# A change to a kernel

A Trainium2 kernel in raw Bass for eight cores. Each change is traced through the code before it is run; then its result is given, and at the end why.

## The inputs

From the reference program:

~~~python
kernel_name = 'mk_adj_preln_d2_adj_r2_88e37d'
~~~

The reference program's inputs, by name, type and shape, before any split over the cores:

~~~text
x: float32 [2048, 256]
adj: int32 [2048, 2048]
nodemask: int32 [2048]
L0_gnn_W: float32 [256, 256]
L0_gnn_attn: float32 [512, 1]
L1_gnn_h_target: float32 [2048, 256]
L1_gnn_ln1_scale: float32 [256]
L1_gnn_ln1_bias: float32 [256]
L1_gnn_Wq: float32 [256, 256]
L1_gnn_bq: float32 [256]
L1_gnn_Wk: float32 [256, 256]
L1_gnn_bk: float32 [256]
L1_gnn_Wv: float32 [256, 256]
L1_gnn_bv: float32 [256]
L1_gnn_Wo: float32 [256, 256]
L1_gnn_bo: float32 [256]
L1_gnn_ln2_scale: float32 [256]
L1_gnn_ln2_bias: float32 [256]
L1_gnn_W1: float32 [256, 1024]
L1_gnn_W2: float32 [1024, 256]
~~~

## The kernel

This version passes the check below. Parts that the changes do not touch are left out, as marked.

~~~python
from contextlib import ExitStack
import concourse.bass as bass
from concourse import mybir
ALU = mybir.AluOpType
ACT = mybir.ActivationFunctionType
AX = mybir.AxisListType
F32 = mybir.dt.float32
F32R = mybir.dt.float32r
BF16 = mybir.dt.bfloat16
I32 = mybir.dt.int32
CORES = 8
P = 128
N = 2048
D = 256
KC = D // P
NT = N // P
HEADS = 8
HD = D // HEADS
HID = 4 * D
MC = HID // P
ROWS = N // CORES
TT = ROWS // P
BANK = 512
EPS = 1e-5
ALPHA = 0.2
# ... lines 26 to 32 stand in the diff
PROJECT_STEP, COPY_STEP = {5: 2, 6: 4, 7: 6}, {5: 4, 6: 7, 7: 9}
WIDTH = [256, 512, 512, 512, 256]
START = [sum(WIDTH[:b]) for b in range(len(WIDTH))]
NB = len(WIDTH)
TILES = [w // P for w in WIDTH]
TILE0 = [s // P for s in START]
# ... lines 39 to 49 left out
RING = 6
KEY_EARLY = START[-2]
HALF = N // 2
CH = 4
BLK = NT // CH
UNITS = HEADS * TT
KEY_SLOT = [2, 3, 4, 5, 6, 7, 0, 1]
# ... lines 57 to 63 stand in the diff
    ctx = ExitStack()
    with ctx:
        def sb(name, shape, dt=F32, scope=ctx):
            return scope.enter_context(nc.sbuf_tensor(name, shape, dt))
        def ps(name, shape):
            return ctx.enter_context(nc.psum_tensor(name, shape, F32))
        def sem(name):
            return ctx.enter_context(nc.semaphore(name))
        def sems(names):
            return [sem(n) for n in names.split()]
        key_dram = nc.dram_tensor("key_split", (2, D, N), F32).ap()
        query_dram = nc.dram_tensor("query_split", (2, D, ROWS), F32).ap()
        ident, ones = sb("ident", [P, P]), sb("ones", [P, P])
# ... lines 77 to 79 left out
        node_i, node = sb("node_i", [P, NT], I32), sb("node", [P, NT])
        targets, own_x = sb("targets", [P, TT, D]), sb("own_x", [P, TT, D])
        stats, mv, rstd = sb("stats", [P, NT, 6]), sb("mv", [P, NT, 2]), sb("rstd", [P, NT])
        tstats, tmv, trstd = sb("tstats", [P, TT, 6]), sb("tmv", [P, TT, 2]), sb("trstd", [P, TT])
        least = sb("least", [P, 4, 2])
        recip = sb("recip", [P, TT, HEADS])
# ... lines 86 to 92 stand in the diff
        score_early = ExitStack()
        score_rows = sb("score_rows", [2, N], scope=score_early)
        score_early.close()
# ... lines 96 to 98 left out
        rowA, rowB = sb("rowA", [P, 2, BANK], scope=graph), sb("rowB", [P, 2, BANK], scope=graph)
        score = sb("score", [P, RING, BANK], scope=graph)
# ... lines 101 to 105 left out
        last_key_a, last_key_b = sb("last_key_a", [P, KC, D], F32R, graph), sb("last_key_b", [P, KC, D + 2], F32R, graph)
# ... lines 107 to 122 left out
        hsT, last_hsT = sb("hsT", [P, KC, BANK], scope=row_early), sb("last_hsT", [P, KC, WIDTH[-1]], scope=row_early)
        row_early.close()
        rows_b, last_rows_b = sb("rows_b", [P, KC, BANK], F32R, graph), sb("last_rows_b", [P, KC, WIDTH[-1]], F32R, graph)
        key_masked = sb("key_masked", [P, KC, BANK], scope=graph)
        key_whole = sb("key_whole", [P, KC, BANK], scope=graph)
        key_a, key_b = sb("key_a", [P, KC, BANK], F32R, graph), sb("key_b", [P, KC, BANK], F32R, graph)
# ... lines 129 to 135 stand in the diff
        weight_whole.close()
        wk_b, wv_b = sb("wk_b", [P, KC, D], F32R, graph), sb("wv_b", [P, KC, D], F32R, graph)
        node_row = sb("node_row", [P, N], BF16, graph)
        w12 = sb("w12", [P, KC, 2], scope=graph)
        s12, rank = sb("s12", [P, NT, 2], scope=graph), sb("rank", [P, NT], scope=graph)
        s2_steep, s2_flat = sb("s2_steep", [P, NT], scope=graph), sb("s2_flat", [P, NT], scope=graph)
        length2, inv_length, bound4, inv_bound4 = (sb(n, [P, 1], scope=graph) for n in ("length2", "inv_length", "bound4", "inv_bound4"))
        square = sb("square", [P, KC], scope=graph)
# ... lines 144 to 153 left out
        post, summed, contextTT, final = (sb(n, [P, TT, D], scope=ffn) for n in ("post", "summed", "contextTT", "final"))
        whole = ExitStack()
        w1, w2 = sb("w1", [P, KC, HID], scope=whole), sb("w2", [P, MC, D], scope=whole)
        whole.close()
        w1_b, w2_b = sb("w1_b", [P, KC, HID], F32R, ffn), sb("w2_b", [P, MC, D], F32R, ffn)
        w1_a, w2_a = sb("w1_a", [P, KC, HID], F32R, ffn), sb("w2_a", [P, MC, D], F32R, ffn)
        hidden_a, hidden_b = (sb(n, [P, MC, ROWS], F32R, ffn) for n in ("hidden_a", "hidden_b"))
        post_a, post_b = (sb(n, [P, KC, ROWS], F32R, ffn) for n in ("post_a", "post_b"))
# ... lines 162 to 177 stand in the diff
        x_in = [sem(f"x_in{g}") for g in range(NT // XG)]
        w0_in, node_in, adj_own_in, small_in, x_block_in, late_in, ffn_in = sems(
            "w0_in node_in adj_own_in small_in x_block_in late_in ffn_in")
        adj_loaded = [[sem(f"adj_loaded{b}_{q}") for q in range(QUARTERS)] for b in range(NB)]
        key_out, query_out, query_stacked, stored = sems("key_out query_out query_stacked stored")
        key_stacked = [sem(f"key_stacked{h}") for h in range(HEADS)]
        ident_zeroed, ident_made, ones_made, node_made, node_row_made, bq_scaled, masked = sems(
            "ident_zeroed ident_made ones_made node_made node_row_made bq_scaled masked")
        A_weights, A_stats, A_aggr, A_var, A_root, A_normed, A_turned, A_hT, A_scored, A_rowed, A_columned, A_scores, A_square, A_length, A_length2, A_inverse, A_bound, A_proj, A_hproj, A_hacc, A_hsum, A_hsummed = sems(
            "A_weights A_stats A_aggr A_var A_root A_normed A_turned A_hT A_scored A_rowed A_columned A_scores A_square A_length A_length2 A_inverse A_bound A_proj A_hproj A_hacc A_hsum A_hsummed")
        B_best, B_bestT, B_col, B_rows, B_rowcopied = sems("B_best B_bestT B_col B_rows B_rowcopied")
# ... lines 189 to 201 stand in the diff
        CHAIN = 7
        def after(eng, s, value):
            if value > 0:
                eng.wait_ge(s, value)
        def at_step(steps, j):
            return [i for i, step in enumerate(steps) if step == j]
        def tiles_before(b):
            return TILE0[b]
# ... lines 210 to 214 left out
        def wait_adj(eng, b, j):
            eng.wait_ge(adj_loaded[b][j // JQ], 16)
# ... lines 217 to 222 left out
        def row_parts_of(b):
            return (last_rows_a, last_rows_b) if b == NB - 1 else (rows_a, rows_b)
        def key_part_rows(b):
# ... lines 226 to 251 stand in the diff
        def _(sp):
            def load_adj(b, quarters=range(QUARTERS)):
                w = WIDTH[b]
                for q in quarters:
                    if b >= 2:
                        masked_before = ((q + 1) * JQ * w - ADJ_AT[b - 2]) // WIDTH[b - 2]
                        after(sp, B_prob, (b - 2) * NT + min(NT, max(masked_before, 0)))
# ... lines 259 to 261 left out
            def load_x(b):
                if b >= 2:
                    sp.wait_ge(E_relu, tiles_before(b))
                sp.dma_start(x_block[:, 0:TILES[b], :], x[START[b]:START[b] + WIDTH[b], :].rearrange("(t p) d -> p t d", p=P)).then_inc(x_block_in, 16)
# ... lines 266 to 268 left out
            for i in range(2):
                sp.dma_start(att[:, i, :], attn0[i * D:(i + 1) * D, :].rearrange("d o -> o d").broadcast_to([P, D])).then_inc(w0_in, 16)
            for g in range(1, NT // XG):
                sp.dma_start(x_in_rows[:, XG * g:XG * (g + 1), :], xv[g]).then_inc(x_in[g], 16)
            sp.dma_start(node_row_i[:], nodemask.rearrange("(a n) -> a n", a=1).broadcast_to([P, N])).then_inc(node_in, 16)
            load_adj(0)
            load_adj(1)
            sp.dma_start(own_x[:], x[0:ROWS, :].rearrange("(t p) d -> p t d", p=P)).then_inc(small_in, 16)
            for dst, w in ((wk, Wk), (wv, Wv), (wq, Wq)):
                sp.dma_start(dst[:], w.rearrange("(c p) n -> p c n", p=P)).then_inc(small_in, 16)
            for dst, v in ((ln1s, ln1_scale), (ln1b, ln1_bias), (bvr, bv)):
                sp.dma_start(dst[:], v.rearrange("(a d) -> a d", a=1).broadcast_to([P, D])).then_inc(small_in, 16)
            with nc.allow_non_contiguous_dma(reason="a few thousand single values, once"):
                for dst, v in ((bq_col, bq), (bk_col, bk), (ln1s_col, ln1_scale), (ln1b_col, ln1_bias), (node_i, nodemask)):
                    sp.dma_start(dst[:], v.rearrange("(c p) -> p c", p=P)).then_inc(small_in, 16)
            sp.wait_ge(A_normed, NT)
            sp.wait_ge(A_turned, PAIRS)
            sp.wait_ge(A_weights, 2 * KC)
            sp.dma_start(target_rows[:], h_target.rearrange("(t p) d -> p t d", p=P)).then_inc(small_in, 16)
            def pass_queries():
                sp.wait_ge(Q_parts, 1)
                for part, src in enumerate((query_a, query_b)):
                    sp.dma_start(query_dram[part].rearrange("(c p) n -> p c n", p=P), src[:].bitcast(F32)).then_inc(query_out, 16)
            def stack_queries():
# ... lines 293 to 298 stand in the diff
                for part, src in enumerate(key_part_rows(b)):
                    sp.dma_start(key_dram[part, m * P:(m + 1) * P, START[b]:START[b] + w], src[:, m, 0:w].bitcast(F32)).then_inc(key_out, 16)
            def stack_early(b, h):
                w = WIDTH[b]
                part_a, part_b = key_part_rows(b)
                sp.wait_ge(E_key_parts, b * KC + 1)
                for r, src in enumerate((part_a, part_b, part_a, part_b)):
                    sp.dma_start(key_stack[r * HD:(r + 1) * HD, KEY_SLOT[h], START[b]:START[b] + w].bitcast(F32),
                                 src[h * HD:(h + 1) * HD, 0, 0:w].bitcast(F32)).then_inc(key_stacked[h], 16)
            def stack_keys(h, lo, hi):
                for r, part in enumerate((0, 1, 0, 1)):
                    sp.dma_start(key_stack[r * HD:(r + 1) * HD, KEY_SLOT[h], lo:hi].bitcast(F32),
                                 key_dram[part, h * HD:(h + 1) * HD, lo:hi]).then_inc(key_stacked[h], 16)
            for b in range(NB):
# ... lines 313 to 315 left out
                    for m in range(KC):
                        store_keys(b - 2, m)
                if b + 2 < NB:
# ... lines 319 to 324 stand in the diff
            sp.wait_ge(B_prob, (NB - 1) * NT)
            sp.dma_start(adj_in[:, 1, OWN_AT:].rearrange("p (t n) -> p t n", t=TT), adj_own.rearrange("(t p) n -> p t n", p=P)).then_inc(adj_own_in, 16)
# ... lines 327 to 333 stand in the diff
            for h in range(1, EARLY_HEADS):
                for b in (NB - 2, NB - 1):
                    stack_early(b, h)
            for b, m in ((NB - 2, 1), (NB - 1, 0), (NB - 1, 1)):
                store_keys(b, m)
            sp.wait_ge(key_out, NB * KC * 32)
            for h in range(EARLY_HEADS, HEADS):
# ... lines 341 to 351 stand in the diff
            for t in range(TT):
                sp.wait_ge(D_out, t + 1)
                sp.dma_start(out[t * P:(t + 1) * P, :], final[:, t, :]).then_inc(stored, 16)
            sp.wait_ge(stored, TT * 16)
        @block.gpsimd
        def _(pool):
            pool.memset(ident[:], 0.0).then_inc(ident_zeroed, 1)
# ... lines 359 to 366 left out
            for g in range(NT // XG):
                at = slice(g * XG, (g + 1) * XG)
                pool.wait_ge(A_var, g + 1)
                pool.tensor_tensor(rstd[:, at], mv[:, at, 1:2].rearrange("p k o -> p (k o)"), minus_half[:, 0:XG], ALU.pow).then_inc(A_root, 1)
# ... lines 371 to 374 left out
            pool.tensor_tensor(hacc[:], hproj[:, 0, :], hproj[:, 1, :], ALU.add).then_inc(A_hacc, 1)
            for t in range(2, NT):
                pool.wait_ge(A_hproj, t // 2 + 1)
                pool.wait_ge(A_hacc, t - 1)
                pool.tensor_tensor(hacc[:], hacc[:], hproj[:, t, :], ALU.add).then_inc(A_hacc, 1)
            pool.wait_ge(small_in, SMALL)
# ... lines 381 to 387 stand in the diff
                pool.wait_ge(Q_var, 1)
                pool.tensor_tensor(trstd[:], tmv[:, :, 1:2].rearrange("p k o -> p (k o)"), minus_half[:, 0:TT], ALU.pow).then_inc(Q_root, 1)
                pool.wait_ge(Q_normed, TT)
                wide = [P, TT, D]
                for n, (row, op) in enumerate(((ln1s, ALU.mult), (ln1b, ALU.add))):
                    after(pool, Q_affine, n)
                    pool.tensor_tensor(target_rows[:], target_rows[:], row[:].rearrange("p (o d) -> p o d", o=1).broadcast_to(wide), op).then_inc(Q_affine, 1)
                pool.wait_ge(Q_affine, 2)
                pool.tensor_tensor(targets[:], target_rows[:], node[:, 0:TT].rearrange("p (t o) -> p t o", o=1).broadcast_to(wide), ALU.mult).then_inc(Q_affine, 1)
            def query_parts():
                pool.wait_ge(Q_whole, 2 * KC)
                pool.tensor_tensor(flat(query_b[:]), flat(target_rows[:]), flat(query_a[:]).bitcast(F32), ALU.subtract).then_inc(Q_parts, 1)
            def less_one_own():
                b = 0
                n = TILES[b]
                pool.tensor_tensor(own_x[:, 0:n, :], own_x[:, 0:n, :], minus_one[:].rearrange("p (a o) -> p a o", o=1).broadcast_to([P, n, D]), ALU.add).then_inc(E_less, 1)
            def residual(b):
# ... lines 405 to 407 left out
                pool.wait_ge(E_straight, tiles_before(b) + n)
                pool.tensor_tensor(rows[:, 0:n, :], rows[:, 0:n, :], straight[:, 0:n, :], ALU.add).then_inc(E_joined, 1)
            def variance(b):
                n, done = TILES[b], 5 * b
                pool.wait_ge(E_square, tiles_before(b) + n)
                pool.tensor_scalar(q_less_mean[:, 0:n], q_sum[:, 0:n], -1.0 / D, None, ALU.mult).then_inc(E_pool_var, 1)
                pool.tensor_scalar(q_squares[:, 0:n], q_squares[:, 0:n], 1.0 / D, None, ALU.mult).then_inc(E_pool_var, 1)
                pool.wait_ge(E_pool_var, done + 2)
                pool.tensor_tensor(q_mean2[:, 0:n], q_less_mean[:, 0:n], q_less_mean[:, 0:n], ALU.mult).then_inc(E_pool_var, 1)
                pool.wait_ge(E_pool_var, done + 3)
                pool.tensor_tensor(q_squares[:, 0:n], q_squares[:, 0:n], q_mean2[:, 0:n], ALU.subtract).then_inc(E_pool_var, 1)
                pool.wait_ge(E_var, b + 1)
                pool.wait_ge(E_pool_var, done + 4)
                pool.tensor_tensor(q_squares[:, 0:n], q_squares[:, 0:n], bmv[:, 0, 0:n, 1:2].rearrange("p k o -> p (k o)"), ALU.add).then_inc(E_pool_var, 1)
                pool.wait_ge(E_pool_var, done + 5)
            def root(b):
# ... lines 424 to 432 left out
                pool.tensor_tensor(brstd[:, 0:n], brstd[:, 0:n], node[:, TILE0[b]:TILE0[b] + n], ALU.mult).then_inc(E_node_root, 1)
                if b < NORM_BY_DVE:
                    pool.wait_ge(E_node_root, b + 1)
                    pool.tensor_tensor(bshift[:, 0:n], q_less_mean[:, 0:n], brstd[:, 0:n], ALU.mult).then_inc(E_shift, 1)
            def key_parts(b):
                w = WIDTH[b]
# ... lines 439 to 450 stand in the diff
                pool.wait_ge(Q_proj, 1)
                for i, (whole, part_a, part_b) in enumerate(((wk, wk_a, wk_b), (wv, wv_a, wv_b))):
                    pool.tensor_scalar(part_a[:], whole[:], 1.0, None, ALU.mult).then_inc(weight_parts_made, 1)
                    pool.wait_ge(weight_parts_made, 2 * i + 1)
                    pool.tensor_tensor(part_b[:], whole[:], part_a[:].bitcast(F32), ALU.subtract).then_inc(weight_parts_made, 1)
            def row_parts(b):
                w = WIDTH[b]
                for c in range(KC):
                    pool.wait_ge(E_hsT, b * KC + c + 1)
                    pool.wait_ge(E_row_whole, b * KC + c + 1)
                    pool.tensor_tensor(rows_b[:, c, 0:w], hsT[:, c, 0:w], rows_a[:, c, 0:w].bitcast(F32), ALU.subtract).then_inc(E_row_parts, 1)
            less_one_own()
            queries()
            for b in range(NB - 1):
# ... lines 465 to 467 left out
                if b == 0:
                    query_parts()
                    key_value_weights()
# ... lines 471 to 483 stand in the diff
                pool.wait_ge(late_in, LATE)
                pool.tensor_tensor(shift_masked[:], bor[:].rearrange("p (o d) -> p o d", o=1).broadcast_to(wide), own_node, ALU.mult).then_inc(D_base, 1)
                pool.wait_ge(D_base, 1)
                pool.tensor_tensor(targets[:], targets[:], shift_masked[:], ALU.add).then_inc(D_base, 1)
                pool.wait_ge(D_base, 2)
                pool.tensor_tensor(shift_masked[:], ln2b[:].rearrange("p (o d) -> p o d", o=1).broadcast_to(wide), own_node, ALU.mult).then_inc(D_base, 1)
            def weight_parts(piece):
                here = slice(piece % 4 * (KC * HID // 4), (piece % 4 + 1) * (KC * HID // 4))
                whole, part_a, part_b = (w[:].rearrange("p c n -> p (c n)")[:, here] for w in ((w1, w1_a, w1_b), (w2, w2_a, w2_b))[piece // 4])
                pool.wait_ge(ffn_in, 32)
                pool.wait_ge(C_qk, 2 * TT * (3 + piece // 4))
# ... lines 495 to 509 stand in the diff
                pool.wait_ge(D_root, 2 * t + 1)
                pool.tensor_tensor(trstd[:, t:t + 1], trstd[:, t:t + 1], node[:, t:t + 1], ALU.mult).then_inc(D_root, 1)
            for t in range(TT):
                pool.wait_ge(D_post, t + 1)
                pool.tensor_tensor(own_x[:, t, :], own_x[:, t, :], post[:, t, :], ALU.add).then_inc(D_total, 1)
        @block.tensor
        def _(pe):
            def turn(dst, src):
# ... lines 518 to 520 left out
            def turn_pair(p):
                for t in (2 * p, 2 * p + 1):
                    pe.wait_ge(A_normed, t + 1)
# ... lines 524 to 543 left out
            def project_pair(p):
# ... lines 545 to 549 left out
                last.then_inc(A_proj, 1)
# ... lines 551 to 561 left out
            def weigh(b, j):
# ... lines 563 to 566 left out
                for k in range(TILES[b]):
                    if j == 0:
                        after(pe, E_weighed, min(tiles_before(b), tiles_before(b - 1) + k + 1) if b else 0)
                    last = pe.matmul(acc(k), score[:, n % RING, k * P:(k + 1) * P], hproj[:, j, :], start=(j == 0), stop=(j == NT - 1))
                last.then_inc(B_sum, 1)
            def keep_warm(products):
                for _ in range(products):
                    pe.matmul(pq[:, 1, 0:D], ident[:], ident[:, 0:1].broadcast_to([P, D]), start=True, stop=True)
# ... lines 575 to 581 stand in the diff
                    for k in range(n):
                        last = turn(pt[:, c, k * P:(k + 1) * P], bent[:, k, c * P:(c + 1) * P])
                last.then_inc(E_turned, 1)
            def project_keys(b, m):
# ... lines 586 to 591 left out
                for i, (weight, rows) in enumerate(products):
                    if rows is part_b:
                        pe.wait_ge(E_row_parts, (b + 1) * KC)
                    for c in range(KC):
                        last = pe.matmul(pa[:, m, 0:w], weight[:, c, m * P:(m + 1) * P], rows[:, c, 0:w],
                                         start=(i == 0 and c == 0), stop=(i == len(products) - 1 and c == KC - 1))
                last.then_inc(E_keyT, 1)
            def project_values(b, k):
                part_a, part_b = row_parts_of(b)
# ... lines 601 to 607 stand in the diff
                        last = pe.matmul(pt[:, k // 2, k % 2 * D:(k % 2 + 1) * D], rows[:, c, k * P:(k + 1) * P], weight[:, c, :],
                                         start=(i == 0 and c == 0), stop=(i == len(products) - 1 and c == KC - 1))
                last.then_inc(E_val, 1)
# ... lines 611 to 686 left out
            for b in (NB - 2, NB - 1):
                turn_block(b)
                keep_warm(6 if b == NB - 2 else 2)
                for m in range(KC):
                    pe.wait_ge(E_key_masked, (b - 1) * KC + m + 1)
                    project_keys(b, m)
                if b == NB - 2:
                    keep_warm(1)
            for b in (NB - 2, NB - 1):
                for k in range(TILES[b]):
# ... lines 697 to 711 stand in the diff
            for n in C_STEPS:
                uq, ua = n + 4, n + 1
                for half in range(2):
                    for c in (2 * half, 2 * half + 1):
                        u, cu, _ = chunk(n, c)
                        if real(u):
                            if cu % 2 == 0:
# ... lines 719 to 737 stand in the diff
                            pe.wait_ge(key_stacked[h], KEY_DMAS[h] * 16)
                        after(pe, C_least, uq * 2 + half - 1)
                        for k in range(2):
                            at = half * HALF + k * BANK
# ... lines 742 to 754 stand in the diff
            for t in range(TT):
                pe.wait_ge(D_copied, t + 1)
                for c in range(KC):
                    last = pe.matmul(pq[:, t, BANK:BANK + D], contextTT[:, t, c * P:(c + 1) * P], wo[:, c, :],
# ... lines 759 to 761 left out
            for t in range(TT):
                pe.wait_ge(D_post, t + 1)
                for c in range(KC):
                    last = turn(pq[:, t, c * P:(c + 1) * P], post[:, t, c * P:(c + 1) * P])
# ... lines 766 to 773 stand in the diff
                for i, (weight, rows) in enumerate(products):
                    if m == 0 and rows is post_b:
                        pe.wait_ge(D_post_parts, TT)
                    for c in range(KC):
                        last = pe.matmul(pt[:, m % 2, 0:ROWS], weight[:, c, m * P:(m + 1) * P], rows[:, c, :],
                                         start=(i == 0 and c == 0), stop=(i == len(products) - 1 and c == KC - 1))
                last.then_inc(D_hidden, 1)
            pe.wait_ge(C_unscaled, UNITS)
# ... lines 782 to 790 left out
        def _(act):
            def copy_rows(b):
                act.wait_ge(B_rows, b + 1)
                for i, row in enumerate((rowA, rowB)):
                    act.copy(row[:, b % 2, 0:WIDTH[b]], pa[:, i, 0:WIDTH[b]]).then_inc(B_rowcopied, 1)
            def copy_score_rows(g):
                act.wait_ge(A_scored, g + 1)
                act.copy(score_rows[:, g * BANK:(g + 1) * BANK], pq[0:2, 0, g % 2 * BANK:(g % 2 + 1) * BANK]).then_inc(A_rowed, 1)
            def copy_pair(p):
                act.wait_ge(A_proj, p + 1)
# ... lines 801 to 829 left out
            def square_centred(b, k):
                act.wait_ge(E_relu, tiles_before(b) + k + 1)
                act.activation(straight[:, k, :], bent[:, k, :], ACT.Square, accum_out=q_squares[:, k:k + 1]).then_inc(E_square, 1)
            def norm(b, k):
                act.wait_ge(E_shift, b + 1)
                act.activation(bent[:, k, :], bent[:, k, :], ACT.Identity, bias=bshift[:, k:k + 1], scale=brstd[:, k:k + 1]).then_inc(E_normed, 1)
            def scale_turned(b, c):
# ... lines 837 to 843 left out
                act.activation(row_parts_of(b)[0][:, c, 0:w], pt[:, c, 0:w], ACT.Identity, bias=ln1b_col[:, c:c + 1], scale=ln1s_col[:, c:c + 1]).then_inc(E_hsT, 1)
                if b not in ROWS_BY_DVE:
                    act.activation(rows_turned(b)[:, c, 0:w], pt[:, c, 0:w], ACT.Identity, bias=ln1b_col[:, c:c + 1], scale=ln1s_col[:, c:c + 1]).then_inc(E_row_whole, 1)
            def shift_keys(b, m):
                w = WIDTH[b]
                act.wait_ge(E_key_masked, b * KC + m + 1)
                if b < NB - 1:
                    after(act, key_out, b * KC * 32)
                part_a = act.activation(key_part_rows(b)[0][:, m, 0:w], key_masked[:, m, 0:w], ACT.Identity, bias=bk_col[:, m:m + 1], scale=1.0)
                if b == NB - 1:
                    part_a.then_inc(E_key, 1)
                else:
                    act.activation(key_whole[:, m, 0:w], key_masked[:, m, 0:w], ACT.Identity, bias=bk_col[:, m:m + 1], scale=1.0).then_inc(E_key, 1)
            def copy_values(b, k):
# ... lines 858 to 869 stand in the diff
                for j in range(NT):
                    n = b * NT + j
                    act.wait_ge(B_score, n + 1)
                    here = score[:, n % RING, 0:WIDTH[b]]
                    act.activation(here, here, ACT.Exp, bias=s2_flat[:, j:j + 1], scale=1.0).then_inc(B_exp, 1)
# ... lines 875 to 901 left out
                    if b == 1 and j == 0:
                        act.wait_ge(A_hsum, 1)
                        act.copy(hsum[:], pa[:, 1, 0:D + 1]).then_inc(A_hsummed, 1)
                    if b == 1 and j == A_QT:
                        act.wait_ge(Q_turned, 1)
                        act.copy(flat(targetT[:]), pa[:, 0, :]).then_inc(Q_copied, 1)
                    if b == 1 and j == A_QP:
                        act.wait_ge(Q_proj, 1)
                        act.wait_ge(bq_scaled, 1)
                        for m in range(KC):
                            for dst in (flat(query_a[:]), flat(target_rows[:])):
                                act.activation(dst[:, m * ROWS:(m + 1) * ROWS], pa[:, 1, m * ROWS:(m + 1) * ROWS], ACT.Identity,
                                               bias=bq_col[:, m:m + 1], scale=-QSCALE).then_inc(Q_whole, 1)
# ... lines 915 to 927 left out
            for b in (last - 1, last):
                for k in range(TILES[b]):
# ... lines 930 to 959 stand in the diff
                exponentiate(1)
            for t in range(TT):
                act.wait_ge(D_turned, t + 1)
                act.copy(contextTT[:, t, :], pq[:, t, 0:D]).then_inc(D_copied, 1)
            for t in range(TT):
                act.wait_ge(D_postT, t + 1)
                act.copy(post_a[:, :, t * P:(t + 1) * P], pq[:, t, 0:D].rearrange("p (c n) -> p c n", n=P)).then_inc(D_postcopied, 1)
            for m in range(MC):
                act.wait_ge(D_hidden, m + 1)
                act.activation(hiddenT[:, m, :], pt[:, m % 2, 0:ROWS], ACT.Gelu_apprx_tanh).then_inc(D_gelu, 1)
        @block.vector
        def _(dve):
            def x_stats(g):
# ... lines 973 to 979 left out
                at = slice(g * XG, (g + 1) * XG)
                dve.tensor_scalar(mv[:, at, 1:2], mv[:, at, 1:2], EPS, None, ALU.add).then_inc(A_var, 1)
# ... lines 982 to 999 left out
            def take_scores(g):
                at = slice(g * XG, (g + 1) * XG)
# ... lines 1002 to 1010 left out
            def find_best(b, j):
                here, src = best[:, 0:WIDTH[b]], adj_tile(b, j)
# ... lines 1013 to 1051 left out
            def mask_probs(b, j):
                n = b * NT + j
                here = score[:, n % RING, 0:WIDTH[b]]
# ... lines 1055 to 1118 left out
            def mask_own(t):
# ... lines 1120 to 1122 left out
                src = adj_in[:, 1, OWN_AT + t * N:OWN_AT + (t + 1) * N]
# ... lines 1124 to 1214 left out
            dve.tensor_tensor(x_block[:, 0:n, :], x_block[:, 0:n, :], straight[:, 0:n, :], ALU.add).then_inc(E_joined, 1)
# ... lines 1216 to 1232 left out
            def mask_and_least(u, half):
                if real(u):
                    if u == 3 and half == 0:
                        dve.wait_ge(key_out, NB * KC * 32)
                    dve.wait_ge(C_qk, u * 2 + half + 1)
                    if half:
                        dve.wait_ge(C_least, u * 2 + 1)
                    at = slice(half * HALF, (half + 1) * HALF)
# ... lines 1241 to 1268 stand in the diff
            for t in range(TT):
                dve.wait_ge(D_attn, t + 1)
                dve.scalar_tensor_tensor(out=summed[:, t, :], in0=pq[:, t, BANK:BANK + D], scalar=node[:, t:t + 1], in1=targets[:, t, :], op0=ALU.mult, op1=ALU.add).then_inc(D_step, 1)
# ... lines 1272 to 1276 left out
                dve.tensor_scalar(tmv[:, t, 1:2], tmv[:, t, 1:2], EPS, None, ALU.add).then_inc(D_var, 1)
                dve.scalar_tensor_tensor(out=summed[:, t, :], in0=summed[:, t, :], scalar=tmv[:, t, 0:1], in1=ln2s[:], op0=ALU.subtract, op1=ALU.mult).then_inc(D_step, 1)
            for t in range(TT):
                dve.wait_ge(D_root, 2 * (t + 1))
                dve.wait_ge(D_step, 4 * (t + 1))
                dve.scalar_tensor_tensor(out=post[:, t, :], in0=summed[:, t, :], scalar=trstd[:, t:t + 1], in1=shift_masked[:, t, :], op0=ALU.mult, op1=ALU.add).then_inc(D_post, 1)
            for t in range(TT):
                dve.wait_ge(D_postcopied, t + 1)
                here = slice(t * P, (t + 1) * P)
                dve.tensor_tensor(post_b[:, :, here], pq[:, t, 0:D].rearrange("p (c n) -> p c n", n=P), post_a[:, :, here].bitcast(F32), ALU.subtract).then_inc(D_post_parts, 1)
            for m in range(MC):
                dve.wait_ge(D_gelu, m + 1)
                dve.tensor_scalar(hidden_a[:, m, :], hiddenT[:, m, :], 1.0, None, ALU.mult).then_inc(D_hidden_parts, 1)
                dve.wait_ge(D_hidden_parts, 2 * m + 1)
                dve.tensor_tensor(hidden_b[:, m, :], hiddenT[:, m, :], hidden_a[:, m, :].bitcast(F32), ALU.subtract).then_inc(D_hidden_parts, 1)
            for t in range(TT):
                dve.wait_ge(D_total, t + 1)
                dve.wait_ge(D_ff, t + 1)
                dve.tensor_tensor(final[:, t, :], own_x[:, t, :], pa[:, t, 0:D], ALU.add).then_inc(D_out, 1)
# ... lines 1296 to 1305 left out
    for core in range(CORES):
# ... lines 1307 to 1319 left out
~~~

## The check

Each version is built for the chip and then run in the instruction-level simulator with its race detector on. The run must end, and the outputs must be finite and agree with the reference within bounds. A version can fail by a data race, a semaphore race, a deadlock, NaN or inf, wrong values, a read of memory that it has not written, or a refusal by the build. The simulator fills memory that was never written with NaN and refuses most reads of bytes that still belong to an earlier tile. The race detector takes semaphore waits and drains, with what follows from them, as order. Queue order serves between TensorE's matmuls and transposes, except in the row-tile case below; on another engine it does not order a compute instruction's write after an earlier compute instruction's read, whatever the distance. It also counts as data races, when nothing orders them, two engines on one PSUM bank and 32-partition quadrant, reads included; two matmuls from different row tiles of one tiling mode into one bank and quadrant; and two Pool instructions in which different Q7 cores both read or both write the same 16 partitions, the cores being counted from each operand's start partition. A wait on an engine's compute instruction covers its earlier compute instructions. Most reads of SBUF or PSUM bytes last written under another tensor's name are refused, padding included.

## Change 1, to the kernel above

~~~diff
--- before.py
+++ after.py
@@ -26,7 +26,8 @@
 MASKED = float(2 ** 100)
 HIGHEST = 3.0e38
 QSCALE = HD ** -0.5
-VW = 2 * HD + 1
+VW = HD + 1
+SECOND = 64
 XG = 4
 PAIRS = NT // 2
 PROJECT_IN, PROJECT_BEST, PROJECT_ROWS, PROJECT_LAST = [[], [], [], [], [], [0, 1]], [], [2], [3, 4]
@@ -57,7 +58,6 @@
 EARLY_HEADS = 2
 OWN_SLOT = HEADS - TT
 OWN_AT = NT * BANK - TT * N
-WEIGHT_PIECES = {5: (0,), 7: (1, 2), 9: (3, 4), 11: (5, 6), 13: (7,)}
 KEY_DMAS = [12 if h < EARLY_HEADS else 4 for h in range(HEADS)]
 def build(nc, x, adj_turned, adj_own, nodemask, W0, attn0, h_target, ln1_scale, ln1_bias, Wq, bq, Wk, bk, Wv, bv, Wo, bo,
           ln2_scale, ln2_bias, W1, W2, out):
@@ -86,7 +86,12 @@
         early = ExitStack()
         x_in_rows, hT = sb("x_in_rows", [P, NT, D], scope=early), sb("hT", [P, KC, N], scope=early)
         early.close()
-        value = sb("value", [P, NT, HEADS, VW], F32R)
+        value = sb("value", [P, NT, HEADS, VW])
+        query_stack = sb("query_stack", [P, HEADS, ROWS], F32R)
+        wo, shift_masked = sb("wo", [P, KC, D]), sb("shift_masked", [P, TT, D])
+        ln2s, ln2b, bor = (sb(n, [P, D]) for n in ("ln2s", "ln2b", "bor"))
+        unscaled = sb("unscaled", [P, TT, HEADS, VW])
+        halves = sb("halves", [P, VW])
         graph = ExitStack()
         adj_in = sb("adj_in", [P, 2, NT * BANK], I32, graph)
         hproj = sb("hproj", [P, NT, D + 1], scope=graph)
@@ -129,7 +134,6 @@
         sum_early = ExitStack()
         hacc = sb("hacc", [P, D + 1], scope=sum_early)
         sum_early.close()
-        value_whole = sb("value_whole", [P, 4, D], scope=graph)
         rows_a = sb("rows_a", [P, KC, BANK], F32R, graph)
         weight_whole = ExitStack()
         wk, wv = sb("wk", [P, KC, D], scope=weight_whole), sb("wv", [P, KC, D], scope=weight_whole)
@@ -162,16 +166,10 @@
         ffn.close()
         key_stack = sb("key_stack", [P, HEADS, N], F32R)
         mask = sb("mask", [P, TT, N], BF16)
-        query_stack = sb("query_stack", [P, HEADS, ROWS], F32R)
         ring = sb("ring", [P, 4, N])
-        probs_a, probs_b = (sb(n, [P, CH, BLK * P], F32R) for n in ("probs_a", "probs_b"))
-        raw = sb("raw", [P, BLK * P])
-        contextT = sb("contextT", [VW, 2, P])
-        unscaled = sb("unscaled", [P, TT, HEADS, VW])
+        probs = sb("probs", [P, CH, BLK * P])
+        contextT = sb("contextT", [SECOND + VW, 2, P])
         context = sb("context", [P, TT, D])
-        wo = sb("wo", [P, KC, D])
-        ln2s, ln2b, bor = (sb(n, [P, D]) for n in ("ln2s", "ln2b", "bor"))
-        shift_masked = sb("shift_masked", [P, TT, D])
         pq = ps("pq", [P, 2, 2 * BANK])
         pt = ps("pt", [P, 2, BANK])
         pa = ps("pa", [P, 2, BANK])
@@ -189,13 +187,13 @@
         B_score, B_exp, B_prob, B_sum = sems("B_score B_exp B_prob B_sum")
         E_weighed, E_inv, E_less, E_straight, E_bent, E_joined, E_x, E_stats, E_aggr, E_square, E_pool_var, E_mean, E_var, E_root, E_shift, E_relu, E_node_root, E_normed, E_turned, E_hsT, E_row_whole = sems(
             "E_weighed E_inv E_less E_straight E_bent E_joined E_x E_stats E_aggr E_square E_pool_var E_mean E_var E_root E_shift E_relu E_node_root E_normed E_turned E_hsT E_row_whole")
-        E_keyT, E_key_masked, E_row_parts, E_key, E_key_parts, E_val, E_value, E_value_parts = sems(
-            "E_keyT E_key_masked E_row_parts E_key E_key_parts E_val E_value E_value_parts")
+        E_keyT, E_key_masked, E_row_parts, E_key, E_key_parts, E_val, E_value = sems(
+            "E_keyT E_key_masked E_row_parts E_key E_key_parts E_val E_value")
         values_ready = sem("values_ready")
         Q_stats, Q_var, Q_root, Q_normed, Q_affine, Q_turned, Q_copied, Q_proj, Q_whole, Q_parts = sems(
             "Q_stats Q_var Q_root Q_normed Q_affine Q_turned Q_copied Q_proj Q_whole Q_parts")
-        C_qk, C_least, C_probs, C_T, C_a, C_raw, C_b, C_pool_b, C_av, C_contextT, C_turned, C_unscaled, C_recip, C_ctx = sems(
-            "C_qk C_least C_probs C_T C_a C_raw C_b C_pool_b C_av C_contextT C_turned C_unscaled C_recip C_ctx")
+        C_qk, C_least, C_probs, C_T, C_even, C_odd, C_av, C_contextT, C_turned, C_unscaled, C_recip, C_ctx = sems(
+            "C_qk C_least C_probs C_T C_even C_odd C_av C_contextT C_turned C_unscaled C_recip C_ctx")
         D_turned, D_copied, D_attn, D_step, D_base, D_var, D_root, D_post, D_total, D_postT, D_postcopied, D_hidden, D_gelu, D_ff, D_out, weight_parts_made, D_post_parts, D_hidden_parts = sems(
             "D_turned D_copied D_attn D_step D_base D_var D_root D_post D_total D_postT D_postcopied D_hidden D_gelu D_ff D_out weight_parts_made D_post_parts D_hidden_parts")
         SMALL, LATE = 13 * 16, 4 * 16
@@ -226,26 +224,18 @@
             return (last_key_a, last_key_b) if b == NB - 1 else (key_a, key_b)
         def x_rows(b):
             return own_x if b == 0 else x_block
-        def by_pool(n, c):
-            return n % 2 == 1 and c == CH - 1
         def chunk(n, c):
             u = n + (1 if c < 2 else 2)
             cu = (c + 2) % CH
             return u, cu, u * CH + cu
         def real(u):
             return 0 <= u < UNITS
-        def wait_parts(eng, u, c):
-            if by_pool(u, c):
-                eng.wait_ge(C_pool_b, u // 2 + 1)
-            else:
-                eng.wait_ge(C_b, u // 2 * (2 * CH - 1) + u % 2 * CH + c + 1)
+        def copied(c):
+            return C_odd if c % 2 else C_even
+        def wait_copied(eng, u, c):
+            eng.wait_ge(copied(c), u * 2 + c // 2 + 1)
         def wait_slot(eng, u, c):
-            u, c = (u, c - 2) if c >= 2 else (u - 1, c + 2)
-            if u >= 0:
-                if by_pool(u, c):
-                    eng.wait_ge(C_a, u * CH + c + 1)
-                else:
-                    wait_parts(eng, u, c)
+            after(eng, copied(c), u * 2 + c // 2)
         C_STEPS = range(-4, UNITS)
         block = ctx.enter_context(nc.Block())
         @block.sync
@@ -293,6 +283,12 @@
                 sp.wait_ge(query_out, 32)
                 for r, part in enumerate((0, 0, 1, 1)):
                     sp.dma_start(query_stack[r * HD:(r + 1) * HD, :, :].bitcast(F32), query_dram[part].rearrange("(h d) n -> d h n", d=HD)).then_inc(query_stacked, 16)
+            def load_late():
+                sp.wait_ge(A_normed, NT)
+                sp.wait_ge(A_proj, PAIRS)
+                sp.dma_start(wo[:], Wo.rearrange("(c p) n -> p c n", p=P)).then_inc(late_in, 16)
+                for dst, v in ((ln2s, ln2_scale), (ln2b, ln2_bias), (bor, bo)):
+                    sp.dma_start(dst[:], v.rearrange("(a d) -> a d", a=1).broadcast_to([P, D])).then_inc(late_in, 16)
             def store_keys(b, m):
                 w = WIDTH[b]
                 sp.wait_ge(E_key_parts, b * KC + m + 1)
@@ -319,6 +315,9 @@
                     load_adj(b + 2, range(3, QUARTERS))
                 if b == 1:
                     pass_queries()
+                    load_late()
+                if b == 2:
+                    stack_queries()
                 if b >= 1:
                     load_x(b)
             sp.wait_ge(key_out, (NB - 2) * KC * 32)
@@ -327,7 +326,6 @@
             for h in range(EARLY_HEADS):
                 stack_keys(h, 0, KEY_EARLY)
             sp.wait_ge(B_sum, NB * NT)
-            stack_queries()
             stack_early(NB - 2, 0)
             store_keys(NB - 2, 0)
             stack_early(NB - 1, 0)
@@ -341,11 +339,8 @@
                 if KEY_SLOT[h] == OWN_SLOT:
                     sp.wait_ge(masked, TT)
                 stack_keys(h, 0, N)
-            sp.wait_ge(E_value_parts, NB)
+            sp.wait_ge(E_value, NT)
             sp.wait_ge(E_key_parts, NB * KC)
-            sp.dma_start(wo[:], Wo.rearrange("(c p) n -> p c n", p=P)).then_inc(late_in, 16)
-            for dst, v in ((ln2s, ln2_scale), (ln2b, ln2_bias), (bor, bo)):
-                sp.dma_start(dst[:], v.rearrange("(a d) -> a d", a=1).broadcast_to([P, D])).then_inc(late_in, 16)
             sp.wait_ge(C_qk, 2 * TT * 2)
             sp.dma_start(w1[:], W1.rearrange("(c p) n -> p c n", p=P)).then_inc(ffn_in, 16)
             sp.dma_start(w2[:], W2.rearrange("(c p) n -> p c n", p=P)).then_inc(ffn_in, 16)
@@ -381,7 +376,8 @@
             pool.tensor_scalar(node[:], node_i[:], 1, None, ALU.is_equal).then_inc(node_made, 1)
             pool.tensor_scalar(bq_col[:], bq_col[:], -QSCALE, None, ALU.mult).then_inc(bq_scaled, 1)
             pool.wait_ge(A_hacc, NT - 1)
-            pool.memset(value[:, :, :, HD:HD + 1].bitcast(F32), 1.0).then_inc(values_ready, 1)
+            pool.memset(value[:, :, :, HD:HD + 1], 1.0).then_inc(values_ready, 1)
+            pool.tensor_tensor(halves[:], ident[:, 0:VW], ident[:, SECOND:SECOND + VW], ALU.add).then_inc(values_ready, 1)
             pool.wait_ge(node_made, 1)
             pool.wait_ge(bq_scaled, 1)
             def queries():
@@ -439,12 +435,6 @@
                 for m in range(KC):
                     pool.wait_ge(E_key, b * KC + m + 1)
                     pool.tensor_tensor(key_b[:, m, 0:w], key_whole[:, m, 0:w], key_a[:, m, 0:w].bitcast(F32), ALU.subtract).then_inc(E_key_parts, 1)
-            def value_parts(b):
-                n = TILES[b]
-                here = value[:, TILE0[b]:TILE0[b] + n, :, :].rearrange("p t h d -> p (t h) d")
-                whole = value_whole[:, 0:n, :].rearrange("p t (h d) -> p (t h) d", d=HD)
-                pool.wait_ge(E_value, 2 * (tiles_before(b) + n))
-                pool.tensor_tensor(here[:, :, HD + 1:VW], whole, here[:, :, 0:HD].bitcast(F32), ALU.subtract).then_inc(E_value_parts, 1)
             def key_value_weights():
                 pool.wait_ge(small_in, SMALL)
                 pool.wait_ge(A_weights, 2 * KC)
@@ -471,13 +461,9 @@
                 if b >= 1:
                     key_parts(b - 1)
                 root(b)
-                if b >= 1:
-                    value_parts(b - 1)
             row_parts(NB - 2)
             root(NB - 1)
             key_parts(NB - 2)
-            value_parts(NB - 2)
-            value_parts(NB - 1)
             def stage_d_adds():
                 wide = [P, TT, D]
                 own_node = node[:, 0:TT].rearrange("p (t o) -> p t o", o=1).broadcast_to(wide)
@@ -495,15 +481,9 @@
                 pool.tensor_scalar(part_a, whole, 1.0, None, ALU.mult).then_inc(weight_parts_made, 1)
                 pool.wait_ge(weight_parts_made, 4 + 2 * piece + 1)
                 pool.tensor_tensor(part_b, whole, part_a.bitcast(F32), ALU.subtract).then_inc(weight_parts_made, 1)
-            for n in range(1, UNITS, 2):
-                pool.wait_ge(C_raw, n // 2 + 1)
-                pool.wait_ge(C_a, (n + 1) * CH)
-                pool.tensor_tensor(probs_b[:, CH - 1, :], raw[:], probs_a[:, CH - 1, :].bitcast(F32), ALU.subtract).then_inc(C_pool_b, 1)
-                if n in WEIGHT_PIECES:
-                    for piece in WEIGHT_PIECES[n]:
-                        weight_parts(piece)
-                if n == 3:
-                    stage_d_adds()
+            stage_d_adds()
+            for piece in range(8):
+                weight_parts(piece)
             for t in range(TT):
                 pool.wait_ge(D_var, t + 1)
                 pool.tensor_tensor(trstd[:, t:t + 1], tmv[:, t, 1:2], minus_half[:, 0:1], ALU.pow).then_inc(D_root, 1)
@@ -575,7 +555,7 @@
             def turn_block(b):
                 n = TILES[b]
                 pe.wait_ge(E_normed, tiles_before(b) + n)
-                after(pe, E_value, 2 * tiles_before(min(b, NB - 2)))
+                after(pe, E_value, tiles_before(min(b, NB - 2)))
                 for copied in (E_hsT, E_row_whole):
                     after(pe, copied, b * KC)
                 for c in range(KC):
@@ -601,7 +581,7 @@
                 for copied in (E_hsT, E_row_whole):
                     pe.wait_ge(copied, (NB if b == NB - 2 else b + 1) * KC)
                 if b == NB - 1:
-                    pe.wait_ge(E_value, 2 * tiles_before(b))
+                    pe.wait_ge(E_value, tiles_before(b))
                 products = [(part_a, wv_a), (part_a, wv_b), (part_b, wv_a)]
                 for i, (rows, weight) in enumerate(products):
                     for c in range(KC):
@@ -697,15 +677,14 @@
                     project_values(b, k)
             def weigh_values(u, c):
                 if u == 0 and c == 0:
-                    pe.wait_ge(values_ready, 1)
-                    pe.wait_ge(E_value_parts, NB)
+                    pe.wait_ge(values_ready, 2)
+                    pe.wait_ge(E_value, NT)
                     pe.wait_ge(E_key_masked, NB * KC)
-                wait_parts(pe, u, c)
+                wait_copied(pe, u, c)
                 for k in range(BLK):
-                    for part in (probs_a, probs_b):
-                        last = pe.matmul(pa[0:VW, u % 2, 0:P], value[:, c * BLK + k, u // TT, :], part[:, c, k * P:(k + 1) * P],
-                                         start=(c + k == 0 and part is probs_a),
-                                         stop=(c == CH - 1 and k == BLK - 1 and part is probs_b))
+                    at = SECOND * (k % 2)
+                    last = pe.matmul(pa[at:at + VW, u % 2, 0:P], value[:, c * BLK + k, u // TT, :], probs[:, c, k * P:(k + 1) * P],
+                                     start=(c == 0 and k < 2), stop=(c == CH - 1 and k >= BLK - 2))
                 last.then_inc(C_av, 1)
             pe.wait_ge(E_weighed, NT)
             pe.wait_ge(query_stacked, 4 * 16)
@@ -719,19 +698,18 @@
                                 pe.wait_ge(C_probs, u * 2 + cu // 2 + 1)
                             wait_slot(pe, u, cu)
                             if u == 0 and cu == 0:
-                                pe.wait_ge(E_value, 2 * NT)
+                                pe.wait_ge(E_value, NT)
                             for k in range(BLK):
                                 last = turn(pt[:, cu % 2, k * P:(k + 1) * P], ring[:, u % 4, (cu * BLK + k) * P:(cu * BLK + k + 1) * P])
                             last.then_inc(C_T, 1)
                     if real(n) and half == 1:
                         pe.wait_ge(C_contextT, n + 1)
-                        pe.transpose(pa[:, n % 2, P:P + VW], contextT[:, n % 2, :], ident[0:VW, 0:VW]).then_inc(C_turned, 1)
+                        pe.matmul(pa[:, n % 2, P:P + VW], contextT[:, n % 2, :], halves[0:SECOND + VW, :], start=True, stop=True).then_inc(C_turned, 1)
                     if real(ua):
                         if half == 0:
                             after(pe, C_unscaled, ua - 1)
                         weigh_values(ua, half * 2)
-                        if not by_pool(ua, half * 2 + 1):
-                            weigh_values(ua, half * 2 + 1)
+                        weigh_values(ua, half * 2 + 1)
                     if real(uq):
                         h, t = uq // TT, uq % TT
                         if t == 0 and half == 0:
@@ -742,13 +720,11 @@
                             last = pe.matmul(pq[:, half, k * BANK:(k + 1) * BANK], query_stack[:, h, t * P:(t + 1) * P],
                                              key_stack[:, KEY_SLOT[h], at:at + BANK], start=True, stop=True)
                         last.then_inc(C_qk, 1)
-                    if real(ua) and by_pool(ua, half * 2 + 1):
-                        weigh_values(ua, half * 2 + 1)
             pe.wait_ge(C_least, UNITS * 2)
             pe.wait_ge(late_in, LATE)
             keep_warm(2)
             for t in range(TT):
-                pe.wait_ge(C_ctx, 3 * (t + 1))
+                pe.wait_ge(C_ctx, 2 * (t + 1))
                 for c in range(KC):
                     last = turn(pq[:, t, c * P:(c + 1) * P], context[:, t, c * P:(c + 1) * P])
                 last.then_inc(D_turned, 1)
@@ -766,8 +742,8 @@
                 last.then_inc(D_postT, 1)
             pe.wait_ge(D_postcopied, TT)
             pe.wait_ge(weight_parts_made, 4 + 2 * 8)
-            pe.wait_ge(C_b, UNITS * CH - UNITS // 2)
-            pe.wait_ge(C_pool_b, UNITS // 2)
+            pe.wait_ge(C_even, UNITS * 2)
+            pe.wait_ge(C_odd, UNITS * 2)
             for m in range(MC):
                 after(pe, D_gelu, m - 1)
                 products = [(w1_a, post_a), (w1_b, post_a), (w1_a, post_b)]
@@ -858,12 +834,9 @@
                 t = TILE0[b] + k
                 src = pt[:, k // 2, k % 2 * D:(k % 2 + 1) * D]
                 act.wait_ge(E_val, TILE0[b] + (k | 1) + 1)
-                if k == 0:
-                    after(act, E_value_parts, b)
                 if t == 0:
                     act.wait_ge(values_ready, 1)
                 act.activation(value[:, t, :, 0:HD], src.rearrange("p (h d) -> p h d", d=HD), ACT.Identity, scale=node[:, t:t + 1]).then_inc(E_value, 1)
-                act.activation(value_whole[:, k, :], src, ACT.Identity, scale=node[:, t:t + 1]).then_inc(E_value, 1)
             def part(b, j, steps):
                 return [k for k in range(TILES[b]) if steps[k // 2] == j]
             for b in range(NB):
@@ -930,30 +903,25 @@
                     copy_values(b, k)
             for n in C_STEPS:
                 ue = n + 3
-                def part_a_of(c):
+                def copy_even(c):
                     u, cu, m = chunk(n, c)
                     if real(u):
                         act.wait_ge(C_T, m + 1)
                         after(act, C_av, m - 3)
-                        if by_pool(u, cu):
-                            after(act, C_pool_b, u // 2)
-                            act.copy(raw[:], pt[:, cu % 2, :]).then_inc(C_raw, 1)
-                        act.copy(probs_a[:, cu, :], pt[:, cu % 2, :]).then_inc(C_a, 1)
+                        act.copy(probs[:, cu, :], pt[:, cu % 2, :]).then_inc(C_even, 1)
                 def exponentiate(half):
                     if real(ue):
                         if half == 0:
                             act.wait_ge(C_least, ue * 2 + 2)
                         here = ring[:, ue % 4, half * HALF:(half + 1) * HALF]
                         act.activation(here, here, ACT.Exp, bias=least[:, ue % 4, 1:2], scale=-1.0).then_inc(C_probs, 1)
-                part_a_of(0)
-                part_a_of(1)
+                copy_even(0)
                 if real(n):
                     act.wait_ge(C_av, (n + 1) * CH)
                     after(act, C_turned, n - 1)
-                    act.copy(contextT[:, n % 2, :], pa[0:VW, n % 2, 0:P]).then_inc(C_contextT, 1)
+                    act.copy(contextT[:, n % 2, :], pa[0:SECOND + VW, n % 2, 0:P]).then_inc(C_contextT, 1)
                 exponentiate(0)
-                part_a_of(2)
-                part_a_of(3)
+                copy_even(2)
                 if real(n):
                     act.wait_ge(C_turned, n + 1)
                     act.copy(unscaled[:, n % TT, n // TT, :], pa[:, n % 2, P:P + VW]).then_inc(C_unscaled, 1)
@@ -1241,28 +1209,25 @@
                     dve.tensor_tensor_reduce(ring[:, u % 4, at], pq[:, half, :], mask[:, u % TT, at], 1.0,
                                              least[:, u % 4, 0:1] if half else HIGHEST, ALU.add, ALU.min,
                                              least[:, u % 4, half:half + 1]).then_inc(C_least, 1)
-            def part_b_of(n, c):
+            def copy_odd(n, c):
                 u, cu, m = chunk(n, c)
-                if real(u) and not by_pool(u, cu):
-                    dve.wait_ge(C_a, m + 1)
-                    dve.tensor_tensor(probs_b[:, cu, :], pt[:, cu % 2, :], probs_a[:, cu, :].bitcast(F32), ALU.subtract).then_inc(C_b, 1)
+                if real(u):
+                    dve.wait_ge(C_T, m + 1)
+                    after(dve, C_av, m - 3)
+                    dve.tensor_copy(probs[:, cu, :], pt[:, cu % 2, :]).then_inc(C_odd, 1)
             def finish_context(t):
                 here = context[:, t, :].rearrange("p (h d) -> p h d", d=HD)
                 dve.wait_ge(C_unscaled, UNITS - TT + 1 + t)
                 dve.reciprocal(recip[:, t, :].rearrange("p (h o) -> p h o", o=1), unscaled[:, t, :, HD:HD + 1]).then_inc(C_recip, 1)
-                dve.tensor_tensor(here, unscaled[:, t, :, 0:HD], unscaled[:, t, :, HD + 1:VW], ALU.add).then_inc(C_ctx, 1)
                 dve.wait_ge(C_recip, t + 1)
-                dve.wait_ge(C_ctx, 3 * t + 1)
-                dve.tensor_tensor(here, here, recip[:, t, :].rearrange("p (h o) -> p h o", o=1).broadcast_to([P, HEADS, HD]), ALU.mult).then_inc(C_ctx, 1)
-                dve.wait_ge(C_ctx, 3 * t + 2)
+                dve.tensor_tensor(here, unscaled[:, t, :, 0:HD], recip[:, t, :].rearrange("p (h o) -> p h o", o=1).broadcast_to([P, HEADS, HD]), ALU.mult).then_inc(C_ctx, 1)
+                dve.wait_ge(C_ctx, 2 * t + 1)
                 dve.tensor_tensor(context[:, t, :], context[:, t, :], bvr[:], ALU.add).then_inc(C_ctx, 1)
             for n in C_STEPS:
                 mask_and_least(n + 3, 1)
-                part_b_of(n, 0)
-                part_b_of(n, 1)
+                copy_odd(n, 1)
                 mask_and_least(n + 4, 0)
-                part_b_of(n, 2)
-                part_b_of(n, 3)
+                copy_odd(n, 3)
             for t in range(TT):
                 finish_context(t)
             dve.wait_ge(D_base, 3)
~~~

### Trace

1. Hunks in order.
- Constants: VW 65 to 33, SECOND = 64; WEIGHT_PIECES dropped.
- SBUF: value becomes F32 with 33 columns. query_stack, wo, shift_masked, ln2s, ln2b, bor, unscaled and the new halves move in front of graph. value_whole goes. After mask now come ring, probs (one buffer), contextT [97,2,P] and context.
- Semaphores: E_value_parts, C_a, C_raw, C_b, C_pool_b go; C_even and C_odd come.
- Helpers: by_pool and wait_parts go; copied and wait_copied come; wait_slot is rewritten.
- SP: load_late at b == 1, stack_queries at b == 2, E_value waited to NT.
- Pool: halves made, values_ready reaches 2, value_parts and the stage C subtractions go, weight pieces run straight.
- PE: fp32 value products to pa[0:33] and pa[64:97]; a product with halves replaces the transpose.
- ACT: copy_values once per tile; even chunks copied. DVE: odd chunks copied; finish_context uses two C_ctx steps.

2. Chunk counts. `chunk(n, c)` gives (n+1, 2), (n+1, 3), (n+2, 0), (n+2, 1). ACT does c = 0 and 2, so C_even reaches 2u+1 after chunk 0 of u and 2u+2 after chunk 2. `wait_copied` asks u*2 + c//2 + 1, which matches; DVE likewise on C_odd. `wait_slot` asks u*2 + c//2: for (3,0), 6, the copy of (2,2), the last reader of pt bank 0. For u = 0 it asks nothing at cu 0 and 1, but E_value >= 16 was waited at cu 0. For m = 30, `after(act, C_av, m - 3)` waits 27, which is chunk 26, the earlier user of probs[:,2]. The counts close.

3. Is there a cycle? At n = 5, PE half 0 turns (6,2) and (6,3), weighs (6,0) and (6,1), copied at step 4, and issues QK 9. ACT copies (6,2) needing C_av 23, DVE (6,3) needing C_av 24; both belong to unit 5, weighed at PE step 4. ACT then makes contextT for unit 5. Half 1 turns (7,0) after copy (6,2). Copy (7,0) needs C_av 25, given in half 0. Ends: n = -4 issues only QK 0 on PE; n = 15 only finishes unit 15. D stage waits C_even and C_odd 32 = UNITS*2. No cycle.

4. Two value groups in one bank. Outputs of 33 partitions from 0 and from 64 cover quadrants 0-1 and 2-3. The Trainium skill's PSUM page says first_mm clears bank by written quadrants, so k = 0 and k = 1 can each start. All contractions use 128 rows, so no second row tile. contextT copies pa[0:97]. Partitions 33-63 hold older pa data, written by `pa[:, m, 0:w]` with w = 256 under the same name. Rows 33-63 of halves are ident[i,0:33] + ident[i,64:97] = 0. Rows 0-32 and 64-96 give the unit matrices, so the product adds both halves. Shapes [97,128] and [97,33] agree.

5. halves and ident. Pool has waited A_hacc 15, its own later instruction, which covers its work on ident. Both operands start at partition 0. PE waits values_ready 2, ACT waits 1 for the memset, which is the first increment. `for copied in` sits inside PE functions, so the outer helper is not shadowed.

6. Moved buffers over early. x_in_rows takes 0-16384 and hT 16384-32768. value ends at 16896, query_stack at 25088, wo 27136, shift_masked 29184, the three rows 32256, unscaled 34368. load_late waits A_normed 16 and A_proj 8, and SP runs it before stack_queries. The scoring products on PE are in lines left out, but PROJECT_STEP puts pairs 5 to 7 inside block 0, whose scores are needed by then. late_in gets 4 increments of 16 = LATE. No fault is visible.

7. Pool's straight run. stage_d_adds waits late_in; the targets it overwrites were turned before Q_whole, which query_parts waited for. weight_parts keeps ffn_in 32 and C_qk 12 or 16, which cover heads 0-2 or 0-3, whatever the order of Pool work. No fault.

8. Moved buffers behind mask. Offsets are counted from the start of graph, which is where key_stack also starts. adj_in is 65536 bytes, as is key_stack; hproj ends at 81984, rowA and rowB at 90176, score at 102464, then lines left out, then last_key_a and last_key_b (2048 + 2064 bytes). value_whole comes later, so last_key_a and last_key_b keep their offsets.
Before: mask ends at 73728, query_stack at 81920, ring slots 0-3 start at 81920, 90112, 98304 and 106496, and probs_a starts at 114688.
After: ring starts at 73728, its slot 3 is 98304-106496, and probs is 106496-114688. So probs sits exactly on the old ring slot 3.

9. What lay under old slot 3? `if u == 3 and half == 0: dve.wait_ge(key_out, NB * KC * 32)` guards the first write of slot 3, and key_out counts the reads by store_keys. Units 0-2 have no such wait, nor had the copies into probs_a. A source of the last stores within 98304-106496 would have raced at u = 2, and one in probs_a at unit 0. The start of last_key_a is at least 102464 plus the omitted buffers. The guard therefore places last_key_a or last_key_b in 106496-114688; the exact address hangs on lines left out.

10. Who guards probs now? ACT at n = -2 runs copy_even(2): `act.copy(probs[:, cu, :], ...)` with u = 0, cu = 0, m = 0. It waits C_T 1 and no C_av. C_T 1 follows PE's waits on key_stacked[0] and, for uq = 2 in half 0 of n = -2, key_stacked[1]. SP issues `for b, m in ((NB - 2, 1), (NB - 1, 0), (NB - 1, 1)): store_keys(b, m)` after those stacks, so their completion says nothing of these reads. Of PE's waits on key_stacked, the first that carries key_out 320 is that on key_stacked[2] at uq = 4, n = 0. DVE copies (0,1) at n = -2 and (0,3) at n = -1, before `mask_and_least(n + 4, 0)` with u = 3. ACT copies (0,2) at n = -1, needing only C_T 3. All four chunks of unit 0 are written with no wait on key_out 320, so the DMAs of store_keys reading last_key_* are not ordered against ACT or DVE writes, wherever in the 8192 bytes they lie.

11. Could E_key_parts or other waits order it? E_key_parts says the parts are written, not stored. The DMA page of the Trainium skill gives the completion semaphore as the order for landed data, and none is waited here. The suspicion stands.

12. Weighing. Counts, the PSUM halves and the early buffers hold up. The key_out guard stayed with ring unit 3 while its bytes became probs, first written by unit 0. The forecast is a data race between store_keys of the last block and the first copies into probs; the doubt is the omitted sizes before last_key_a.

Verdict before the run: it fails with a data race (chance of passing: 17 in 100).

### Result

The version failed with a data race.

~~~text
RaceCondition: Single-core race (core 0)
WRITE(probs) without proper synchronization with prior op READ(last_key_a) that updates key_out to 272, but this WRITE only waited on key_out >= 224. The prior op is SDMA packets on HWDGE queue of SP (qSPDynamicHW) engines 0,1,2,3,4,5,6,7,8,9,10,11,12,13,14,15 (#96 on engine 0).
Prior Instruction I-184 :  SP DMACopy wait:S[E_key_parts]>=9 out=[dt.float32@key_split_set+1792:[[2048, 128], [1, 256]]] in=[dt.float32@last_key_a_set:[[512, 128], [1, 256]]] queue=qSPDynamicHW mode=Copy oob_is_err=True cce_op=AluOpType.bypass single_packet=False ant_dge_precooked=True  update:S[key_out]+=16
Current Instruction I-3971 : DVE TensorCopy wait:S[C_T]>=2 out=[dt.float32@probs_set+512:[[2048, 128], [1, 512]]] in=[dt.float32@pt_set+512:[[1024, 128], [1, 512]]]  update:S[C_odd]++1
~~~

## Trying a fix

Step 10 found this fault. WRITE(probs) is DVE's copy of chunk (0,1), waiting C_T 2; READ(last_key_a) is store_keys(4, 0), taking key_out from 256 to 272, beyond the covered 224. Allocating probs before ring returns these bytes to slot 3, behind its key_out wait of 320.

~~~diff
--- before.py
+++ after.py
@@ -167,6 +167,6 @@
         key_stack = sb("key_stack", [P, HEADS, N], F32R)
         mask = sb("mask", [P, TT, N], BF16)
+        probs = sb("probs", [P, CH, BLK * P])
         ring = sb("ring", [P, 4, N])
-        probs = sb("probs", [P, CH, BLK * P])
         contextT = sb("contextT", [SECOND + VW, 2, P])
         context = sb("context", [P, TT, D])
~~~

From the start of graph, probs takes 73728 to 81920, over hproj, where the failing version's ring slot 0 was written before any C_T. Ring returns to 81920 to 114688, its passing place, with slot 3 guarded at u == 3. The total and contextT's address stay. No wait is added, so no deadlock. The remaining risk is a later fault in the 33-column products, contextT or most of stage D, which the stopped run had not reached. Chance of passing: 86 in 100.

The patched version passed the check.

The pass confirms the new order of probs and ring, and the counts, the 33-column products and stage D in the simulator; the patched version was not run on a chip. It cures the fault: the keys' bytes are again written by ring slot 3, behind its guard. It adds no wait and gives up no part of the change. Waits for key_out 320 before unit 0's copies on ACT and DVE would also order these writes; that version was not run.

## Why change 1 failed

ACT or DVE may rewrite bytes that a DMA reads only when the write is ordered after those reads, as by a wait that covers the DMA's completion. A wait which shows only that the source was written, or that a DMA issued earlier has ended, does not give that order. The Trainium skill's DMA page gives the completion semaphore as the order that a kernel author has. Before the change, `if u == 3 and half == 0:` with its wait on key_out protected these bytes.

A chip could be harmed too: late reads could store probabilities in key_dram, which stack_keys reads for heads 2 to 7. How often this would happen was not measured.

The trace in hindsight. Steps 8 to 10 decided it: step 8 put probs on old ring slot 3, step 9 read the key_out guard as a sign of last_key_* there, and step 10 showed that unit 0 has no such wait. Step 9 was an inference across left-out buffers; the message confirms it for last_key_a.

Step 4 is false in "All contractions use 128 rows": the product of contextT with halves contracts SECOND + VW = 97; the value products do use 128. Step 6 partly rested on omitted lines; the patched version's pass settles its doubts for the simulator.

To carry over. When buffers move, shrink or go in or before a reused region, recompute the byte range of each later buffer. Check that the order after the old occupant's last DMA read, here a wait, still precedes the first write by whichever buffer now covers those bytes.
